# A change to a kernel

A Trainium2 kernel in raw Bass. Each change is traced through the code before it is run; then its result is given, and at the end why.

## The inputs

From the reference program:

~~~python
kernel_name = 'mk_seq_preln_d1_jaxref_r8_657a26'
~~~

The reference program's inputs, by name, type and shape:

~~~text
L0_attn_x: float32 [1, 2048, 128]
L0_attn_wq: float32 [128, 128]
L0_attn_bq: float32 [128]
L0_attn_wk: float32 [128, 128]
L0_attn_bk: float32 [128]
L0_attn_wv: float32 [128, 128]
L0_attn_bv: float32 [128]
L0_attn_wo: float32 [128, 128]
L0_attn_bo: float32 [128]
L0_attn_wqi: float32 [64, 128]
L0_attn_bqi: float32 [64]
L0_attn_wki: float32 [64, 128]
L0_attn_bki: float32 [64]
L0_ffn_ln1_w: float32 [128]
L0_ffn_ln1_b: float32 [128]
L0_ffn_w_qkv: float32 [128, 384]
L0_ffn_w_proj: float32 [128, 128]
L0_ffn_ln2_w: float32 [128]
L0_ffn_ln2_b: float32 [128]
L0_ffn_gate_w: float32 [128, 8]
L0_ffn_gate_b: float32 [8]
L0_ffn_w1: float32 [8, 128, 512]
L0_ffn_w2: float32 [8, 512, 128]
~~~

## The kernel

This version passes the check below. Parts that the changes do not touch are left out, as marked.

~~~python
from contextlib import ExitStack
import concourse.bass as bass
from concourse import mybir
F32 = mybir.dt.float32
BF16 = mybir.dt.bfloat16
I32 = mybir.dt.int32
ALU = mybir.AluOpType
ACT = mybir.ActivationFunctionType
AX_X = mybir.AxisListType.X
P = 128
S = 2048
D = 128
H = 16
DH = D // H
WORK = 64
ASSOC = S - WORK
TOPK = 64
IDX = 64
E = 8
HID = 4 * D
EPS = 1e-5
SCALE = float(DH) ** -0.5
QG = 512
GROUPS = S // QG
TPG = QG // P
TILES = S // P
PASSES = 2
PAIRS = H // 2
PPP = PAIRS // PASSES
STEPS = TILES * PPP
GSTEPS = PASSES * STEPS
SLOTS = 6
KQ = SLOTS * DH
KROWS = KQ + 3
VW = DH + 1
Q_PART = (0, 0, 0, 1, 1, 2)
K_PART = (0, 1, 2, 0, 1, 0)
MASK = 2.0 ** 117
TAKEN = -3.0e38
KEPT = 3.0e38
STRIPES = 64
TIE = 2.0 ** -100
SHIFT = (0.0, 48.0)
LIMIT = (72.0, 116.0)
ROUNDS = TOPK // 8
COPIES = -(-ASSOC // QG)
PIECES = COPIES + STRIPES // 8 + ROUNDS + 1
FIRST_PIECE = 22
def piece_at(s):
    k = s - FIRST_PIECE
    return divmod(k, PIECES) if 0 <= k < TPG * PIECES else None
def count_at(s):
    k = s - 6 - FIRST_PIECE
    return k // PIECES if 0 <= k < TPG * PIECES and k % PIECES == PIECES - 1 else None
CHECK_STEP = 114
CAREFUL_STEP = 121
def masked_on_vector(g, s):
    return s % 2 == 0 and (s % 8 != 6 or g == GROUPS - 1)
MASKED_BEFORE = [[sum(masked_on_vector(g, i) for i in range(s)) for s in range(GSTEPS + 1)] for g in range(GROUPS)]
def vector_masks(g, s):
    return sum(MASKED_BEFORE[i][GSTEPS] for i in range(g)) + MASKED_BEFORE[g][s]
def build(nc, in_, out):
    ctx = ExitStack()
    with ctx:
        def sb(name, shape, dt):
            return ctx.enter_context(nc.sbuf_tensor(name, shape, dt))
        def ps(name, shape, dt):
            return ctx.enter_context(nc.psum_tensor(name, shape, dt))
        def sem(name):
            return ctx.enter_context(nc.semaphore(name))
        x = sb("x", [P, TILES, D], F32)
        xT = sb("xT", [P, S], F32)
        Qs = sb("Qs", [P, 2, S], BF16)
        Ks = sb("Ks", [P, 2, S], BF16)
        KA = sb("KA", [P, PAIRS, S], BF16)
        QA = sb("QA", [P, H, QG], BF16)
        VA = sb("VA", [P, TILES, H, VW], F32)
        Pb = sb("Pb", [P, 4, 2 * QG], F32)
        MT = sb("MT", [P, 2, TILES, QG], BF16)
        Mq = sb("Mq", [P, 2, S], BF16)
        sw = sb("sw", [P, ASSOC], F32)
        tie = sb("tie", [P, S], F32)
        kiT = sb("kiT", [IDX, S], F32)
        qiT = sb("qiT", [IDX, S], F32)
        OT = sb("OT", [P, PASSES, 2, QG], F32)
        msc = sw[0:H, 0:2 * QG].rearrange("p (a n) -> p a n", a=2)
        att = sb("att", [P, TPG, D], F32)
        attT = sb("attT", [P, QG], F32)
        Ms = sb("Ms", [H, 3, QG], BF16)
        mx = sb("mx", [P, TILES, H], F32)
        ngm = sb("ngm", [P, TILES, H], F32)
        nq = sb("nq", [P, TILES, H], F32)
        ok = sb("ok", [P, TILES, H], F32)
        mv = sb("mv", [P, TILES, 2], F32)
        st = sb("st", [P, TILES, 6], F32)
        ve = sb("ve", [P, TILES], F32)
        rs = sb("rs", [P, TILES], F32)
        rt = sb("rt", [P, TILES], F32)
        mhalf = sb("mhalf", [P, TILES], F32)
        top8 = sb("top8", [P, 8], F32)
        cand = sb("cand", [P, STRIPES * 8], F32)
        cnt = sb("cnt", [P, TILES], F32)
        cm = sb("cm", [P, 4], F32)
        rec = sb("rec", [P, 2, H], F32)
        kn = sb("kn", [H, GROUPS], F32)
        kd = sb("kd", [H, 2 + H], F32)
        fl = sb("fl", [P, 4], F32)
        fli = sb("fli", [1, GROUPS + 1], I32)
        ident = sb("ident", [P, P], F32)
        identb = sb("identb", [P, P], BF16)
        ones = sb("ones", [H, P], F32)
        hmask = sb("hmask", [P, H], F32)
        w_q = sb("w_q", [P, 2, D], F32)
        w_k = sb("w_k", [P, 2, D], F32)
        w_v = sb("w_v", [P, 2, D], F32)
        w_o = sb("w_o", [P, 2, D], F32)
        w_i = sb("w_i", [P, 2, IDX], F32)
        colb = sb("colb", [P, 8], F32)
        bv = sb("bv", [P, D], F32)
        bo = sb("bo", [P, D], F32)
        gw = sb("gw", [P, E], F32)
        gb = sb("gb", [P, E], F32)
        rank = sb("rank", [P, E], F32)
        Lo = Mq
        y = tie[:, :].rearrange("p (t d) -> p t d", d=D)
        mtflat = MT[:, :, :, :].rearrange("p a b c -> p (a b c)")
        Kbd = mtflat[:, 0:2 * H * WORK].rearrange("p (a h n) -> p a h n", a=2, h=H)
        sqq = Pb[:, 0, 0:QG]
        sqk = Pb[:, 0, QG:2 * QG]
        qf = Pb[:, 1, 0:QG]
        qr = Pb[:, 1, QG:2 * QG]
        kf = Pb[:, 2, 0:QG]
        kr = Pb[:, 2, QG:2 * QG]
        w1 = mtflat[:, 0:2 * E * HID].bitcast(F32).rearrange("p (e h) -> p e h", e=E)
        w2 = mtflat[:, 2 * E * HID:4 * E * HID].bitcast(F32).rearrange("p (e c d) -> p e c d", e=E, c=4)
        hT = Pb[:, :, :].rearrange("p a b -> p (a b)").rearrange("p (a c n) -> p a c n", a=2, c=4)
        lg = sb("lg", [P, TPG, E], F32)
        l1 = sb("l1", [P, TPG, E], F32)
        lm = sb("lm", [P, TPG], F32)
        oh = sb("oh", [P, TPG, E], F32)
        acc = attT[:, :].rearrange("p (t d) -> p t d", d=D)
        qm = attT[:, :].bitcast(BF16)[:, 0:2 * P].rearrange("p (a n) -> p a n", a=2)
        cs = att[:, :, :].rearrange("p t d -> p (t d)")
        Sp = ps("Sp", [P, 4, QG], F32)
        Po = ps("Po", [P, 2, QG], F32)
        X = ps("X", [P, 2, QG], F32)
        qd = [nc.dram_tensor(f"q_rows{a}", [D, SLOTS, S], BF16).ap() for a in range(2)]
        kd_ = [nc.dram_tensor(f"k_rows{a}", [D, SLOTS, S], BF16).ap() for a in range(2)]
        md = [nc.dram_tensor(f"shift_rows{a}", [3, H, S], BF16).ap() for a in range(2)]
        s_x = [sem(f"x_loaded{g}") for g in range(GROUPS)]
        s_w = sem("weights_loaded")
        s_moe_w = sem("expert_weights_loaded")
        s_const = sem("constants_ready")
        s_id0 = sem("identity_zeroed")
        s_id = sem("identity_ready")
        s_init = sem("vector_init_done")
        s_ones = sem("operands_filled")
        s_var = sem("variance_ready")
        s_pow = sem("rsqrt_guess_ready")
        s_xg = sem("normalised_tiles_ready")
        s_xt_ps = sem("tiles_transposed")
        s_xT = sem("xT_ready")
        s_q_ps = sem("q_projected")
        s_k_ps = sem("k_projected")
        s_v_ps = sem("v_projected")
        s_i_ps = sem("index_projected")
        s_qf = sem("q_float_ready")
        s_kf = sem("k_float_ready")
        s_qs = sem("q_parts_ready")
        s_ks = sem("k_parts_ready")
        s_va = sem("values_ready")
        s_iT = sem("index_rows_ready")
        s_sqq = sem("q_squares_ready")
        s_sqk = sem("k_squares_ready")
        s_nq_ps = sem("q_norms_summed")
        s_kn_ps = sem("k_norms_summed")
        s_kn = sem("k_norm_max_taken")
        s_kbd = sem("window_keys_ready")
        s_win_ps = sem("window_scores_ready")
        s_win = sem("window_max_taken")
        s_ngm = sem("shift_ready")
        s_m_ps = sem("shift_transposed")
        s_ms = sem("shift_parts_ready")
        s_kdg = sem("k_norm_diagonal_ready")
        s_kb_ps = sem("k_norm_spread")
        s_ok = sem("bound_checked")
        s_ok_ps = sem("bound_transposed")
        s_flag = sem("flag_ready")
        s_qd = sem("q_rows_stored")
        s_kd = sem("k_rows_stored")
        s_md = sem("shift_rows_stored")
        s_ka = sem("k_operand_loaded")
        s_qa = [sem(f"q_operand_loaded{i}") for i in range(PASSES)]
        s_qk = sem("scores_ready")
        s_exp = sem("weights_exp_done")
        s_pv = sem("weights_used")
        s_po = sem("outputs_copied")
        s_ot_ps = sem("outputs_transposed")
        s_att = sem("outputs_normalised")
        s_attT_ps = sem("att_transposed")
        s_attT = sem("attT_ready")
        s_wo_ps = sem("att_projected")
        s_res = sem("residual_added")
        s_idx_ps = sem("index_scores_ready")
        s_idx = sem("index_scores_copied")
        s_mq = sem("mask_ready")
        s_mt = [sem(f"mask_transposed{i}") for i in range(2)]
        s_ln2 = sem("moe_tiles_ready")
        s_g_ps = sem("gate_scores_ready")
        s_h_ps = sem("hidden_ready")
        s_h = sem("gelu_done")
        s_y_ps = sem("expert_output_ready")
        s_y = sem("expert_output_added")
        s_fin = sem("result_ready")
        s_out = sem("result_stored")
        s_chain = sem("vector_chain")
        s_vm = sem("weights_masked")
        s_cnt = sem("selection_counted")
        s_cok = sem("counts_checked")
        s_cok_ps = sem("counts_transposed")
        s_cflag = sem("count_flag_ready")
        class Careful:
            def __init__(self, n):
                self.idx_ps = sem(f"c{n}_index_scores_ready")
                self.idx = sem(f"c{n}_index_scores_copied")
                self.mq = sem(f"c{n}_mask_ready")
                self.mt = sem(f"c{n}_mask_transposed")
                self.q = sem(f"c{n}_head_q_ready")
                self.sc = sem(f"c{n}_scores_ready")
                self.add = sem(f"c{n}_scores_masked")
                self.red = sem(f"c{n}_chunk_max_taken")
                self.mx = sem(f"c{n}_head_max_taken")
                self.ngm = sem(f"c{n}_shift_ready")
                self.m_ps = sem(f"c{n}_shift_transposed")
                self.ms = sem(f"c{n}_shift_parts_ready")
                self.md = sem(f"c{n}_shift_rows_stored")
                self.chain = sem(f"c{n}_vector_chain")
        care = [Careful(n) for n in range(GROUPS + 1)]
        block = ctx.enter_context(nc.Block())
        @block.sync
        def _(sp):
            for g in range(GROUPS):
                sp.dma_start(x[:, g * TPG:(g + 1) * TPG, :],
                             in_["x"].rearrange("b (t p) d -> p (b t) d", p=P)[:, g * TPG:(g + 1) * TPG, :]
# ... lines 245 to 258 left out
            def store_parts(a):
                for part, slots, dram, done in ((Ks, K_PART, kd_[a], s_kd), (Qs, Q_PART, qd[a], s_qd)):
                    sp.wait_ge(s_ks if part is Ks else s_qs, GROUPS * (a + 1))
                    for slot in range(SLOTS):
                        src = part[:, slots[slot], :] if slots[slot] < 2 else Lo[:, int(part is Ks), :]
                        sp.dma_start(dram[:, slot, :], src).then_inc(done, 16)
            def load_k(a):
                sp.wait_ge(s_kd, 16 * SLOTS * (a + 1))
                if a:
                    sp.wait_ge(s_qk, GROUPS * GSTEPS)
                else:
                    sp.wait_ge(s_ones, 4)
                rows = kd_[a].rearrange("(j hx d) s n -> hx (d s) j n", hx=2, d=DH)
                for hx in range(2):
                    sp.dma_start(KA[64 * hx:64 * hx + KQ, :, :], rows[hx]).then_inc(s_ka, 16)
            def store_shifts(a):
                for g in range(GROUPS):
                    sp.wait_ge(s_ms, GROUPS * a + g + 1)
                    sp.dma_start(md[a].rearrange("s h n -> h s n")[:, :, g * QG:(g + 1) * QG], Ms[:, :, :]
                                 ).then_inc(s_md, 16)
            def load_q(G, hh):
                a, g = divmod(G, GROUPS)
                if g == 0 and hh == 0:
                    sp.wait_ge(s_qd, 16 * SLOTS * (a + 1))
                    sp.wait_ge(s_md, 16 * GROUPS * (a + 1))
                if 2 * G + hh >= 2:
                    sp.wait_ge(s_qk, STEPS * (2 * G + hh - 1))
# ... lines 286 to 294 left out
            def transpose_mask(t):
                sp.wait_ge(s_cnt, t + 1)
                g, tt = divmod(t, TPG)
                if g >= 2 and tt == 0:
                    sp.wait_ge(s_qk, GSTEPS * (g - 1))
                    sp.wait_ge(s_vm, vector_masks(g - 2, GSTEPS))
                sp.dma_start_transpose(MT[:, g % 2, :, tt * P:(tt + 1) * P], Mq[:, t % 2, :]
                                       ).then_inc(s_mt[t % 2], 16)
            def careful(a, groups, c):
                if a == 0:
                    g = groups[0]
                    for i in range(2):
                        sp.wait_ge(s_mt[i], 16 * 2 * (g + 1))
                    for tt in range(TPG):
                        sp.wait_ge(c.mq, tt + 1)
                        sp.dma_start_transpose(MT[:, g % 2, :, tt * P:(tt + 1) * P], Mq[:, tt % 2, :]
                                               ).then_inc(c.mt, 16)
                        sp.wait_ge(c.mt, 16 * (tt + 1))
                for i, g in enumerate(groups):
                    sp.wait_ge(c.ms, i + 1)
                    sp.dma_start(md[a].rearrange("s h n -> h s n")[:, :, g * QG:(g + 1) * QG], Ms[:, :, :]
                                 ).then_inc(c.md, 16)
                    sp.wait_ge(c.md, 16 * (i + 1))
# ... lines 318 to 321 left out
            for g in range(GROUPS):
# ... lines 323 to 326 left out
                with sp.If(fine == 0):
                    if g == 0:
                        sp.wait_ge(s_md, 16 * GROUPS)
                    careful(0, [g], care[g])
                load_q(g, 0)
# ... lines 332 to 337 left out
            with sp.If(fine == 0):
                sp.wait_ge(s_md, 16 * 2 * GROUPS)
                careful(1, list(range(GROUPS)), care[GROUPS])
            load_q(GROUPS, 0)
# ... lines 342 to 385 left out
        def _(act):
            def prologue(a):
                for g in range(GROUPS):
                    G = GROUPS * a + g
# ... lines 390 to 408 left out
            def count(t):
                act.wait_ge(s_mq, t + 1)
                m = Mq[:, t % 2, 0:ASSOC]
                nc.scalar.activation(m, m, ACT.Identity, accum_out=cnt[:, t:t + 1]).then_inc(s_cnt, 1)
            def attention(a):
                for G in range(GROUPS * a, GROUPS * (a + 1)):
                    for s in range(GSTEPS):
                        if a == 0 and G + 1 < GROUPS and count_at(s) is not None:
                            count((G + 1) * TPG + count_at(s))
                        n = GSTEPS * G + s
                        act.wait_ge(s_qk, n + 1)
                        if n >= 4:
                            act.wait_ge(s_pv, (n - 4) // 2 + 1)
                        nc.scalar.activation(Pb[:, n % 4, :], Sp[:, 2 * (n % 2):2 * (n % 2) + 2, :], ACT.Exp
                                             ).then_inc(s_exp, 1)
# ... lines 424 to 430 left out
            for g in range(GROUPS):
                G = 2 * GROUPS + g
# ... lines 433 to 444 left out
        def _(pe):
            mm = nc.tensor.matmul
            def transpose_tiles(G):
                pe.wait_ge(s_xg, G + 1)
                if G:
                    pe.wait_ge(s_xT, G)
                for tt in range(TPG):
                    last = nc.tensor.transpose(X[:, 0, tt * P:(tt + 1) * P], att[:, tt, :], ident[:, :])
                last.then_inc(s_xt_ps, 1)
                pe.wait_ge(s_xT, G + 1)
            def prologue(a):
                if a:
                    pe.wait_ge(s_res, GROUPS)
                for g in range(GROUPS):
                    G = GROUPS * a + g
# ... lines 460 to 508 left out
                for g in range(GROUPS):
                    G = GROUPS * a + g
# ... lines 511 to 520 left out
            def index_chunk(t, c):
                i = 4 * t + c
                w = min(QG, ASSOC - c * QG)
                if i >= 2:
                    pe.wait_ge(s_idx, i - 1)
                mm(X[:, c % 2, 0:w], qiT[:, t * P:(t + 1) * P], kiT[:, c * QG:c * QG + w], start=True, stop=True
                   ).then_inc(s_idx_ps, 1)
            def check_counts(g):
                pe.wait_ge(s_cok, g + 1)
                nc.tensor.transpose(X[0:1, 1, 0:P], fl[:, 2:3], ident[:, :]).then_inc(s_cok_ps, 1)
            def exact_max(i, t, c):
                with pe.Fori(0, H) as h:
                    pe.wait_ge(c.q, h + (i * H + 1))
                    for ch in range(4):
                        if ch >= 2:
                            pe.wait_ge(c.red, h * 4 + (4 * i * H + ch - 1))
                        for n, (qp, kp) in enumerate(((0, 0), (0, 1), (1, 0))):
                            last = mm(X[:, ch % 2, :], qm[:, qp, :], Ks[:, kp, ch * QG:(ch + 1) * QG],
                                      start=(n == 0), stop=(n == 2), skip_group_check=True)
                        last.then_inc(c.sc, 1)
            def careful(a, groups, c):
                for i, g in enumerate(groups):
                    for tt in range(TPG):
                        t = g * TPG + tt
                        if a == 0:
                            for ch in range(COPIES):
                                w = min(QG, ASSOC - ch * QG)
                                if ch >= 2:
                                    pe.wait_ge(c.idx, COPIES * tt + ch - 1)
                                elif tt:
                                    pe.wait_ge(c.mx, H * tt)
                                mm(X[:, ch % 2, 0:w], qiT[:, t * P:(t + 1) * P], kiT[:, ch * QG:ch * QG + w],
                                   start=True, stop=True).then_inc(c.idx_ps, 1)
                            pe.wait_ge(c.idx, COPIES * (tt + 1))
                        exact_max(TPG * i + tt, t, c)
                    pe.wait_ge(c.ngm, i + 1)
                    if i:
                        pe.wait_ge(c.ms, i)
                    for tt in range(TPG):
                        last = nc.tensor.transpose(X[0:H, 1, tt * P:(tt + 1) * P], ngm[:, g * TPG + tt, :],
                                                   ident[:, :])
                    last.then_inc(c.m_ps, 1)
                pe.wait_ge(c.ms, len(groups))
                if a == 0:
                    pe.wait_ge(c.mt, 16 * TPG)
            def care_for(g):
                pe.wait_ge(s_cflag, g + 1)
                fine = pe.value_load(fli[0:1, g:g + 1], min_val=0, max_val=1)
                with pe.If(fine == 0):
                    careful(0, [g], care[g])
# ... lines 571 to 605 left out
            def tail_outputs(G):
                pe.wait_ge(s_po, 2 * (G + 1))
                for tt in range(TPG):
                    if tt >= 2:
                        pe.wait_ge(s_att, TPG * G + tt - 1)
                    for i in range(4):
                        last = nc.tensor.transpose(X[:, tt % 2, i * P:(i + 1) * P],
                                                   OT[:, i // 2, i % 2, tt * P:(tt + 1) * P], ident[:, :])
                    last.then_inc(s_ot_ps, 1)
            def tail_transpose(G):
                pe.wait_ge(s_att, TPG * (G + 1))
                for tt in range(TPG):
                    last = nc.tensor.transpose(X[:, 0, tt * P:(tt + 1) * P], att[:, tt, :], ident[:, :])
                last.then_inc(s_attT_ps, 1)
            def tail_project(G):
                pe.wait_ge(s_attT, G + 1)
                for tt in range(TPG):
                    last = mm(X[:, 1, tt * P:(tt + 1) * P], attT[:, tt * P:(tt + 1) * P], w_o[:, G // GROUPS, :],
                              start=True, stop=True)
                last.then_inc(s_wo_ps, 1)
            def attention(a):
# ... lines 627 to 655 left out
                G = GROUPS * (a + 1) - 1
# ... lines 657 to 686 left out
                def hidden(e):
                    for c in range(4):
                        i = 4 * (g * E + e) + c
                        if i >= 4:
                            pe.wait_ge(s_h, i - 3)
                        mm(Sp[:, c, :], w1[:, e, c * P:(c + 1) * P], xT[:, cols], start=True, stop=True
                           ).then_inc(s_h_ps, 1)
                def output(e):
                    i = g * E + e
                    pe.wait_ge(s_h, 4 * (i + 1))
                    if i >= 2:
                        pe.wait_ge(s_y, i - 1)
                    for tt in range(TPG):
                        for c in range(4):
                            last = mm(Po[:, i % 2, tt * P:(tt + 1) * P], hT[:, i % 2, c, tt * P:(tt + 1) * P],
                                      w2[:, e, c, :], start=(c == 0), stop=(c == 3), skip_group_check=True)
                    last.then_inc(s_y_ps, 1)
                hidden(0)
                for e in range(E):
                    if e + 1 < E:
                        hidden(e + 1)
                    output(e)
        @block.vector
        def _(dve):
            v = nc.vector
            def chain(done):
                count = [0]
                def link(ins):
                    count[0] += 1
                    ins.then_inc(done, 1)
                    dve.wait_ge(done, count[0])
                return link
            link = chain(s_chain)
            def statistics(src, n):
                for t in range(TILES):
                    if n == 0 and t % TPG == 0:
                        dve.wait_ge(s_x[t // TPG], 16)
                    last = v.bn_stats(st[:, t, :], src[:, t, :])
                link(last)
                for t in range(TILES):
                    last = v.bn_aggr(mv[:, t, :], st[:, t, :])
                link(last)
                v.tensor_scalar(ve[:, :], mv[:, :, 1], EPS, None, ALU.add).then_inc(s_var, 1)
                dve.wait_ge(s_var, n + 1)
                dve.wait_ge(s_pow, n + 1)
                link(v.tensor_tensor(rt[:, :], rs[:, :], rs[:, :], ALU.mult))
                link(v.tensor_tensor(rt[:, :], rt[:, :], ve[:, :], ALU.mult))
                link(v.tensor_scalar(rt[:, :], rt[:, :], -0.5, 1.5, ALU.mult, ALU.add))
                link(v.tensor_tensor(rs[:, :], rs[:, :], rt[:, :], ALU.mult))
            def normalise(dst, src, t):
                return v.tensor_scalar(dst, src[:, t, :], mv[:, t, 0:1], rs[:, t:t + 1], ALU.subtract, ALU.mult)
            def tiles_for_transpose(src, G):
                if G:
                    dve.wait_ge(s_xt_ps, G)
                for tt in range(TPG):
                    last = normalise(att[:, tt, :], src, (G % GROUPS) * TPG + tt)
                last.then_inc(s_xg, 1)
            def split(full, rest, high, middle, low, link=link):
                link(v.tensor_copy(high, full))
                link(v.tensor_tensor(rest, full, high, ALU.subtract))
                link(v.tensor_copy(middle, rest))
                return v.tensor_tensor(low, rest, middle, ALU.subtract)
            def prologue(a, src):
                if a:
                    dve.wait_ge(s_attT_ps, GROUPS)
                    dve.wait_ge(s_qd, 16 * SLOTS)
                    dve.wait_ge(s_kd, 16 * SLOTS)
                    dve.wait_ge(s_mt[0], 16 * TILES // 2)
                    dve.wait_ge(s_mt[1], 16 * TILES // 2)
                tiles_for_transpose(src, GROUPS * a)
                for g in range(GROUPS):
                    G = GROUPS * a + g
                    cols = slice(g * QG, (g + 1) * QG)
                    if g + 1 < GROUPS:
                        tiles_for_transpose(src, G + 1)
                    dve.wait_ge(s_q_ps, G + 1)
                    if G:
                        dve.wait_ge(s_sqq, G)
                    if a == 0:
                        v.tensor_scalar(qf, Sp[:, 0, :], colb[:, 0:1], SCALE, ALU.add, ALU.mult).then_inc(s_qf, 1)
                    else:
                        v.tensor_scalar(qf, Sp[:, 0, :], SCALE, None, ALU.mult).then_inc(s_qf, 1)
                    dve.wait_ge(s_k_ps, G + 1)
                    if a == 0:
                        v.tensor_scalar(kf, Sp[:, 1, :], colb[:, 1:2], None, ALU.add).then_inc(s_kf, 1)
                    else:
                        v.tensor_copy(kf, Sp[:, 1, :]).then_inc(s_kf, 1)
                    dve.wait_ge(s_qf, G + 1)
                    split(qf, qr, Qs[:, 0, cols], Qs[:, 1, cols], Lo[:, 0, cols]).then_inc(s_qs, 1)
                    dve.wait_ge(s_kf, G + 1)
                    split(kf, kr, Ks[:, 0, cols], Ks[:, 1, cols], Lo[:, 1, cols]).then_inc(s_ks, 1)
                    dve.wait_ge(s_v_ps, G + 1)
                    dve.wait_ge(s_ones, 1)
                    vdst = VA[:, g * TPG:(g + 1) * TPG, :, 0:DH]
                    vsrc = Sp[:, 2, :].rearrange("p (t h d) -> p t h d", t=TPG, h=H)
                    if a == 0:
                        for tt in range(TPG):
                            last = v.tensor_tensor(vdst[:, tt], vsrc[:, tt],
                                                   bv[:, :].rearrange("p (h d) -> p h d", h=H), ALU.add)
                    else:
                        last = v.tensor_copy(vdst, vsrc)
                    last.then_inc(s_va, 1)
                    dve.wait_ge(s_kn_ps, G + 1)
                    v.tensor_reduce(kn[:, g:g + 1], X[0:H, 1, :], AX_X, ALU.max).then_inc(s_kn, 1)
                dve.wait_ge(s_ks, GROUPS * (a + 1))
                for part in range(2):
                    last = v.tensor_tensor(Kbd[:, part], Ks[:, part, ASSOC:S].unsqueeze(1).to_broadcast([P, H, WORK]),
                                           hmask[:, :].unsqueeze(2).to_broadcast([P, H, WORK]), ALU.mult)
                last.then_inc(s_kbd, 1)
                dve.wait_ge(s_kn, GROUPS * (a + 1))
                link(v.tensor_reduce(kd[:, 0:1], kn[:, :], AX_X, ALU.max))
                v.tensor_scalar(kd[:, 2:2 + H], ident[0:H, 0:H], kd[:, 0:1], None, ALU.mult).then_inc(s_kdg, 1)
                for t in range(TILES):
                    n = TILES * a + t
                    dve.wait_ge(s_win_ps, n + 1)
                    v.tensor_reduce(mx[:, t, :],
                                    Sp[:, 2 * (t % 2):2 * (t % 2) + 2, :].rearrange("p b (h n) -> p (b h) n", n=WORK),
                                    AX_X, ALU.max).then_inc(s_win, 1)
                dve.wait_ge(s_win, TILES * (a + 1))
                v.tensor_scalar(ngm[:, :, :], mx[:, :, :], -1.0, -SHIFT[a], ALU.mult, ALU.add).then_inc(s_ngm, 1)
                dve.wait_ge(s_nq_ps, GROUPS * (a + 1))
                link(v.tensor_copy(nq[:, :, :], Po[:, 0, 0:TILES * H].rearrange("p (t h) -> p t h", h=H)))
                dve.wait_ge(s_kb_ps, a + 1)
                link(v.tensor_tensor(nq[:, :, :], nq[:, :, :],
                                     Po[:, 1, 0:H].unsqueeze(1).to_broadcast([P, TILES, H]), ALU.mult))
                if a == 0:
                    link(v.tensor_scalar(ok[:, :, :], nq[:, :, :], 4.0, LIMIT[0] ** 2, ALU.mult, ALU.is_le))
                else:
                    link(v.tensor_scalar(mx[:, :, :], mx[:, :, :], LIMIT[1], None, ALU.add))
                    link(v.tensor_scalar(ok[:, :, :], mx[:, :, :], 0.0, None, ALU.max))
                    link(v.tensor_tensor(mx[:, :, :], ok[:, :, :], mx[:, :, :], ALU.mult))
                    link(v.tensor_tensor(ok[:, :, :], nq[:, :, :], mx[:, :, :], ALU.is_le))
                v.tensor_reduce(fl[:, 0:1], ok[:, :, :].rearrange("p t h -> p (t h)"), AX_X, ALU.min
                                ).then_inc(s_ok, 1)
                for g in range(GROUPS):
                    G = GROUPS * a + g
                    dve.wait_ge(s_m_ps, G + 1)
                    if G:
                        dve.wait_ge(s_md, 16 * G)
                    link(v.tensor_copy(msc[:, 0, :], X[0:H, 1, :]))
                    split(msc[:, 0, :], msc[:, 1, :], Ms[:, 0, :], Ms[:, 1, :], Ms[:, 2, :]).then_inc(s_ms, 1)
                dve.wait_ge(s_ok_ps, a + 1)
                link(v.tensor_reduce(fl[0:1, 1:2], X[0:1, 1, 0:P], AX_X, ALU.min))
                v.tensor_copy(fli[0:1, GROUPS:GROUPS + 1], fl[0:1, 1:2]).then_inc(s_flag, 1)
                dve.wait_ge(s_flag, a + 1)
            def copy_index_scores(k):
                n = min(QG, ASSOC - k * QG)
                return v.scalar_tensor_tensor(out=sw[:, k * QG:k * QG + n], in0=X[:, k % 2, 0:n], scalar=0.0,
                                              in1=tie[:, k * QG:k * QG + n], op0=ALU.max, op1=ALU.add)
            def write_mask(t, threshold):
                return v.tensor_scalar(Mq[:, t % 2, 0:ASSOC], sw[:, :], threshold, -MASK, ALU.is_le, ALU.mult)
            def select(t, k):
                if k < COPIES:
                    i = COPIES * t + k
                    dve.wait_ge(s_idx_ps, i + 1)
                    if k == 0 and t:
                        dve.wait_ge(s_mq, t)
                    copy_index_scores(k).then_inc(s_idx, 1)
                    if k == COPIES - 1:
                        dve.wait_ge(s_idx, i + 1)
                elif k < COPIES + STRIPES // 8:
                    for i in range(8 * (k - COPIES), 8 * (k - COPIES) + 8):
                        last = v.max(cand[:, 8 * i:8 * i + 8], sw[:, i:ASSOC:STRIPES])
                    if k == COPIES + STRIPES // 8 - 1:
                        link(last)
                elif k < PIECES - 2:
                    link(v.max(top8[:, :], cand[:, :]))
                    link(v.match_replace(cand[:, :], top8[:, :], cand[:, :], TAKEN))
                elif k == PIECES - 2:
                    link(v.max(top8[:, :], cand[:, :]))
                    link(v.match_replace(sw[:, :], top8[:, :], sw[:, :], KEPT))
                else:
                    if t >= 2:
                        dve.wait_ge(s_mt[t % 2], 16 * (t // 2))
                    write_mask(t, top8[:, 7:8]).then_inc(s_mq, 1)
            def check_counts(g):
                dve.wait_ge(s_cnt, TPG * (g + 1))
                link(v.tensor_scalar(cm[:, :], cnt[:, g * TPG:(g + 1) * TPG], -MASK * (ASSOC - TOPK), None,
                                     ALU.is_equal))
                v.tensor_reduce(fl[:, 2:3], cm[:, :], AX_X, ALU.min).then_inc(s_cok, 1)
            def flag_group(g):
                dve.wait_ge(s_cok_ps, g + 1)
                link(v.tensor_reduce(fl[0:1, 3:4], X[0:1, 1, 0:P], AX_X, ALU.min))
                v.tensor_tensor(fli[0:1, g:g + 1], fl[0:1, 3:4], fl[0:1, 1:2], ALU.min).then_inc(s_cflag, 1)
            def care_for(g):
                dve.wait_ge(s_cflag, g + 1)
                fine = dve.value_load(fli[0:1, g:g + 1], min_val=0, max_val=1)
                with dve.If(fine == 0):
                    careful(0, [g], care[g])
            def exact_max(a, i, t, c):
                with dve.Fori(0, H) as h:
                    v.tensor_scalar(qm, Qs[:, :, t * P:(t + 1) * P], hmask[:, bass.ds(h, 1)], None, ALU.mult
                                    ).then_inc(c.q, 1)
                    for ch in range(4):
                        dve.wait_ge(c.sc, h * 4 + (4 * i * H + ch + 1))
                        if a == 0:
                            v.tensor_tensor(cs, X[:, ch % 2, :], Mq[:, t % 2, ch * QG:(ch + 1) * QG], ALU.add
                                            ).then_inc(c.add, 1)
                            dve.wait_ge(c.add, h * 4 + (4 * i * H + ch + 1))
                            v.tensor_reduce(cm[:, ch:ch + 1], cs, AX_X, ALU.max).then_inc(c.red, 1)
                        else:
                            v.tensor_reduce(cm[:, ch:ch + 1], X[:, ch % 2, :], AX_X, ALU.max).then_inc(c.red, 1)
                        dve.wait_ge(c.red, h * 4 + (4 * i * H + ch + 1))
                    v.tensor_reduce(mx[:, t, bass.ds(h, 1)], cm[:, :], AX_X, ALU.max).then_inc(c.mx, 1)
                    dve.wait_ge(c.mx, h + (i * H + 1))
            def careful(a, groups, c):
                follow = chain(c.chain)
                for i, g in enumerate(groups):
                    for tt in range(TPG):
                        t = g * TPG + tt
                        if a == 0:
                            for k in range(COPIES):
                                dve.wait_ge(c.idx_ps, COPIES * tt + k + 1)
                                copy_index_scores(k).then_inc(c.idx, 1)
                            dve.wait_ge(c.idx, COPIES * (tt + 1))
                            for _ in range(ROUNDS):
                                follow(v.max(top8[:, :], sw[:, :]))
                                follow(v.match_replace(sw[:, :], top8[:, :], sw[:, :], TAKEN))
                            for buf in range(2):
                                dve.wait_ge(s_mt[buf], 16 * 2 * (g + 1))
                            if tt >= 2:
                                dve.wait_ge(c.mt, 16 * (tt - 1))
                            follow(v.tensor_scalar(Mq[:, tt % 2, 0:ASSOC], sw[:, :], TAKEN, -MASK, ALU.is_gt,
                                                   ALU.mult))
                            v.tensor_copy(cm[:, 0:1], cm[:, 0:1]).then_inc(c.mq, 1)
                            dve.wait_ge(c.mq, tt + 1)
                        exact_max(a, TPG * i + tt, t, c)
                    part = slice(g * TPG, (g + 1) * TPG)
                    v.tensor_scalar(ngm[:, part, :], mx[:, part, :], -1.0, -SHIFT[a], ALU.mult, ALU.add
                                    ).then_inc(c.ngm, 1)
                    dve.wait_ge(c.m_ps, i + 1)
                    if i:
                        dve.wait_ge(c.md, 16 * i)
                    follow(v.tensor_copy(msc[:, 0, :], X[0:H, 1, :]))
                    split(msc[:, 0, :], msc[:, 1, :], Ms[:, 0, :], Ms[:, 1, :], Ms[:, 2, :], follow
                          ).then_inc(c.ms, 1)
                if a == 0:
                    dve.wait_ge(c.mt, 16 * TPG)
                dve.wait_ge(c.md, 16 * len(groups))
            def mask_weights(G, s):
                n = GSTEPS * G + s
                kb = s % STEPS // PPP
                w = Pb[:, n % 4, :].rearrange("p (b n) -> p b n", b=2)
                dve.wait_ge(s_exp, n + 1)
                v.scalar_tensor_tensor(out=w, in0=MT[:, G % 2, kb, :].unsqueeze(1).to_broadcast([P, 2, QG]),
                                       scalar=MASK, in1=w, op0=ALU.add, op1=ALU.min).then_inc(s_vm, 1)
            def copy_outputs(G, hh):
                dve.wait_ge(s_pv, (GSTEPS * G + STEPS * (hh + 1)) // 2)
                if G and hh == 0:
                    dve.wait_ge(s_ot_ps, TPG * G)
                v.tensor_copy(OT[:, hh, :, :], Po[:, :, :]).then_inc(s_po, 1)
            def tail_normalise(G):
                for tt in range(TPG):
                    n = TPG * G + tt
                    dve.wait_ge(s_ot_ps, n + 1)
                    o = X[:, tt % 2, :].rearrange("p (h c) -> p h c", h=H)
                    link(v.reciprocal(rec[:, tt % 2, :], o[:, :, DH]))
                    v.tensor_tensor(att[:, tt, :].rearrange("p (h d) -> p h d", h=H), o[:, :, 0:DH],
                                    rec[:, tt % 2, :].unsqueeze(2).to_broadcast([P, H, DH]), ALU.mult
                                    ).then_inc(s_att, 1)
            def tail_copy(G):
                dve.wait_ge(s_attT_ps, G + 1)
                v.tensor_copy(attT[:, :], X[:, 0, :]).then_inc(s_attT, 1)
            def tail_residual(G):
                a, g = divmod(G, GROUPS)
                dve.wait_ge(s_wo_ps, G + 1)
                res = (x if a == 0 else y)[:, g * TPG:(g + 1) * TPG, :]
                o = X[:, 1, :].rearrange("p (t d) -> p t d", d=D)
                if a == 0:
                    link(v.tensor_tensor(acc[:, :, :], o, bo[:, :].unsqueeze(1).to_broadcast([P, TPG, D]), ALU.add))
                    v.tensor_tensor(res, res, acc[:, :, :], ALU.add).then_inc(s_res, 1)
                else:
                    v.tensor_tensor(res, res, o, ALU.add).then_inc(s_res, 1)
            def attention(a):
                for G in range(GROUPS * a, GROUPS * (a + 1)):
                    g = G % GROUPS
                    for i in range(2 if a == 0 else 0):
                        dve.wait_ge(s_mt[i], 16 * 2 * (g + 1))
                    for s in range(GSTEPS):
                        if a == 0 and masked_on_vector(g, s):
                            mask_weights(G, s)
                        if g:
                            if s == 7:
                                tail_normalise(G - 1)
                            if s == 15:
                                tail_copy(G - 1)
                            if s == 20:
                                tail_residual(G - 1)
                        if a == 0 and g + 1 < GROUPS:
                            if piece_at(s):
                                select((g + 1) * TPG + piece_at(s)[0], piece_at(s)[1])
                            if s == CHECK_STEP:
                                check_counts(g + 1)
                            if s == CHECK_STEP + 4:
                                flag_group(g + 1)
                            if s == CAREFUL_STEP:
                                care_for(g + 1)
                        if s == STEPS + 1:
                            copy_outputs(G, 0)
                    copy_outputs(G, 1)
                tail_normalise(G)
                tail_copy(G)
                tail_residual(G)
            v.memset(ones[:, :], 1.0)
            v.memset(Po[:, :, :], 0.0).then_inc(s_init, 1)
            dve.wait_ge(s_init, 1)
            statistics(x, 0)
            dve.wait_ge(s_const, 3)
            v.tensor_scalar(tie[:, :], tie[:, :].bitcast(I32), -TIE, None, ALU.mult)
            link(v.tensor_scalar(rank[:, :], rank[:, :].bitcast(I32), 1.0, None, ALU.mult))
            dve.wait_ge(s_w, 16 * WEIGHT_LOADS)
            dve.wait_ge(s_id, 3)
            prologue(0, x)
            dve.wait_ge(s_qd, 16 * SLOTS)
            dve.wait_ge(s_kd, 16 * SLOTS)
            link(v.memset(Mq[:, :, ASSOC:S], 0.0))
            for t in range(TPG):
                for k in range(PIECES):
                    select(t, k)
            check_counts(0)
            flag_group(0)
            care_for(0)
            attention(0)
            dve.wait_ge(s_res, GROUPS)
            statistics(x, 1)
            for t in range(TILES):
                last = normalise(y[:, t, :], x, t)
            link(last)
            statistics(y, 2)
            prologue(1, y)
            fine = dve.value_load(fli[0:1, GROUPS:GROUPS + 1], min_val=0, max_val=1)
            with dve.If(fine == 0):
                careful(1, list(range(GROUPS)), care[GROUPS])
            attention(1)
            dve.wait_ge(s_res, 2 * GROUPS)
            statistics(y, 3)
            dve.wait_ge(s_attT_ps, 2 * GROUPS)
            tiles_for_transpose(y, 2 * GROUPS)
            for g in range(GROUPS):
                G = 2 * GROUPS + g
                if g + 1 < GROUPS:
                    tiles_for_transpose(y, G + 1)
                dve.wait_ge(s_g_ps, g + 1)
                link(v.tensor_tensor(lg[:, :, :], X[:, 1, 0:TPG * E].rearrange("p (t e) -> p t e", e=E),
                                     gb[:, :].unsqueeze(1).to_broadcast([P, TPG, E]), ALU.add))
                link(v.tensor_reduce(lm[:, :], lg[:, :, :], AX_X, ALU.max))
                link(v.tensor_tensor(l1[:, :, :], lg[:, :, :], lm[:, :].unsqueeze(2).to_broadcast([P, TPG, E]),
                                     ALU.is_equal))
                link(v.tensor_tensor(l1[:, :, :], l1[:, :, :], rank[:, :].unsqueeze(1).to_broadcast([P, TPG, E]),
                                     ALU.mult))
                link(v.tensor_reduce(lm[:, :], l1[:, :, :], AX_X, ALU.max))
                link(v.tensor_tensor(oh[:, :, :], l1[:, :, :], lm[:, :].unsqueeze(2).to_broadcast([P, TPG, E]),
                                     ALU.is_equal))
                res = x[:, g * TPG:(g + 1) * TPG, :]
                link(v.tensor_tensor(res, res, y[:, g * TPG:(g + 1) * TPG, :], ALU.add))
                for e in range(E):
                    i = g * E + e
                    dve.wait_ge(s_y_ps, i + 1)
                    for tt in range(TPG):
                        last = v.scalar_tensor_tensor(out=res[:, tt, :], in0=Po[:, i % 2, tt * P:(tt + 1) * P],
                                                      scalar=oh[:, tt, e:e + 1], in1=res[:, tt, :],
                                                      op0=ALU.mult, op1=ALU.add)
                    last.then_inc(s_y, 1)
                    dve.wait_ge(s_y, i + 1)
                v.tensor_copy(lm[:, 0:1], lm[:, 0:1]).then_inc(s_fin, 1)
WEIGHT_LOADS = 22
def kernel(**inputs):
    import numpy as np
    import concourse.bacc as bacc
    from concourse.bass_utils import run_bass_kernel_spmd
    def flat(name):
        return np.ascontiguousarray(inputs[name])
    def turned(name):
        return np.ascontiguousarray(np.asarray(inputs[name]).T)
    given = {
        "x": flat("L0_attn_x"), "wqT": turned("L0_attn_wq"), "bq": flat("L0_attn_bq"), "wkT": turned("L0_attn_wk"),
        "bk": flat("L0_attn_bk"), "wvT": turned("L0_attn_wv"), "bv": flat("L0_attn_bv"), "woT": turned("L0_attn_wo"),
        "bo": flat("L0_attn_bo"), "wqiT": turned("L0_attn_wqi"), "bqi": flat("L0_attn_bqi"),
        "wkiT": turned("L0_attn_wki"), "bki": flat("L0_attn_bki"), "ln1_w": flat("L0_ffn_ln1_w"),
        "ln1_b": flat("L0_ffn_ln1_b"), "w_qkv": flat("L0_ffn_w_qkv"), "w_proj": flat("L0_ffn_w_proj"),
        "ln2_w": flat("L0_ffn_ln2_w"), "ln2_b": flat("L0_ffn_ln2_b"), "gate_w": flat("L0_ffn_gate_w"),
        "gate_b": flat("L0_ffn_gate_b"), "w1": flat("L0_ffn_w1"), "w2": flat("L0_ffn_w2"),
    }
    nc = bacc.Bacc("TRN2", target_bir_lowering=False, num_devices=1)
    in_ = {n: nc.dram_tensor(f"in_{n}", a.shape, mybir.dt.from_np(a.dtype), kind="ExternalInput").ap()
           for n, a in given.items()}
    out = nc.dram_tensor("out", (1, S, D), F32, kind="ExternalOutput").ap()
    build(nc, in_, out)
    r = run_bass_kernel_spmd(nc, [{f"in_{n}": a for n, a in given.items()}], core_ids=[0])
    return r.results[0]["out"]
~~~

## The check

Each version is built for the chip and then run in the instruction-level simulator with its race detector on. The run must end, and the outputs must be finite and agree with the reference within bounds. A version can fail by a data race, a semaphore race, a deadlock, NaN or inf, wrong values, a read of memory that it has not written, or a refusal by the build. The simulator fills memory that was never written with NaN and refuses most reads of bytes that still belong to an earlier tile. The race detector takes semaphore waits and drains, with what follows from them, as order. Queue order serves between TensorE's matmuls and transposes, except in the row-tile case below; on another engine it does not order a compute instruction's write after an earlier compute instruction's read, whatever the distance. It also counts as data races, when nothing orders them, two engines on one PSUM bank and 32-partition quadrant, reads included; two matmuls from different row tiles of one tiling mode into one bank and quadrant; and two Pool instructions in which different Q7 cores both read or both write the same 16 partitions, the cores being counted from each operand's start partition. A wait on an engine's compute instruction covers its earlier compute instructions. Most reads of SBUF or PSUM bytes last written under another tensor's name are refused, padding included.

## Change 1, to the kernel above

~~~diff
--- before.py
+++ after.py
@@ -41,7 +41,7 @@
 STRIPES = 64
 TIE = 2.0 ** -100
 SHIFT = (0.0, 48.0)
-LIMIT = (72.0, 116.0)
+LIMIT = (0.0, -1.0e6)
 ROUNDS = TOPK // 8
 COPIES = -(-ASSOC // QG)
 PIECES = COPIES + STRIPES // 8 + ROUNDS + 1
~~~

### Trace

1. The diff has one hunk. `LIMIT` goes from `(72.0, 116.0)` to `(0.0, -1.0e6)`. It feeds only the two `ok` computations in the vector `prologue`, hence `fl`, `fli` and every `fine` flag. No shape, bank or semaphore changes directly.

2. Pass 0: `ok` is `nq*4.0 <= LIMIT[0]**2`, that is `<= 0.0`. Products of squared norms are positive, so `ok` is 0 and `fl[0,1]` is 0. `flag_group` takes the min with `fl[0:1, 1:2]`, so `fli[g]` is 0 for g = 0..3 and `careful(0, [g], care[g])` runs four times. Pass 1: `mx - 1e6` is negative, `max(.,0)` gives 0, the product is a zero, and `nq <= 0` is false. `fli[GROUPS]` is 0 and `careful(1, [0..3], care[4])` runs. The change therefore exercises the fallback.

3. Are the fallback's values right? Eight rounds of `v.max` and `match_replace(..., TAKEN)` take 64 entries. `is_gt TAKEN` then `mult -MASK` leaves 0 on those and -2^117 elsewhere. `ngm = -mx - SHIFT[a]` uses a maximum from three bf16 products. At shift 48 the largest weight is about e^-48, a normal fp32 number, and the division by the row sum cancels it. The values hold.

4. PSUM X in `careful(0)`: for tile 0, PE has passed `s_cflag`, after DVE's earlier X reads. Chunk 2 waits `c.idx >= 1`, chunk 3 waits 2. Tile 1 starts with `c.mx >= 16`. In `exact_max`, i=0, h=0: chunk 2 waits `c.red >= 1`. For h=1, `c.q >= 2` comes after DVE waited `c.red >= 4`. Last head of i=15: chunk 3 waits 60+960+2 = 1022. Each bank is released before reuse.

5. `qm` aliases `attT` and `cs` aliases `att`, views of the same tensors. The previous head's `qm` is read by PE until `c.sc`, which DVE waits four times before rewriting it. PE last read `att` in `tail_transpose`, closed by `s_attT_ps`, and `attT` in `tail_project`, closed by `s_wo_ps`. `cs` is ordered by `c.add` and `c.red`.

6. Mq and MT: the first rewrite follows `s_mt[buf] >= 16*2*(g+1)` and the ACT count through `s_cnt`. At tt=2 DVE waits `c.mt >= 16`, at tt=3 it waits 32. SP transposes one tile at a time. Both PE and DVE leave after `c.mt >= 64`. No gap there.

7. `Ms`: who reads it last before `careful` overwrites it? `store_shifts` DMAs it to `md`, incrementing `s_md` by 16. In the prologue, DVE waits `s_md >= 16*G` before writing G. In pass 0 the last wait is for 48, so the DMA of g=3 is still open. In `careful(0,[0])`, `if i:` is false. Yet SP runs `if g == 0: sp.wait_ge(s_md, 16 * GROUPS)` before its first careful transpose, and DVE waits `c.mt >= 16` at tt=2, before touching `Ms`. This orders group 0. Groups 1 to 3 follow the preceding `c.md` wait.

8. The same question in pass 1. The prologue's last write, G=7, waits `s_md >= 112`; SP then issues the store of that `Ms`, ending at 128. In `careful(1)`, i=0, `a == 0` is false, so the whole block with `c.mt` is skipped. DVE's waits before the `split` into `Ms` are `c.sc`, `c.red`, `c.mx`, its own `c.chain` and `c.m_ps >= 1`. `c.sc` and `c.m_ps` come from PE, whose `careful` up to that point waits only `c.q`, `c.red` and `c.ngm`. `if i:` skips `c.md`.

9. Does SP's `sp.wait_ge(s_md, 16 * 2 * GROUPS)` help? It precedes `careful(1, ...)` on SP, but SP's next act is `wait_ge(c.ms, 1)`, which DVE's write itself produces. SP signals nothing to DVE or PE in between. The Trainium skill's DMA page says a DMA's data is known done only by its full completion count, and DVE never observes 128 here. Hours of intervening DVE work are distance, not order. The DMA read of `Ms` and the new write have no printed order.

10. PE's entry into `careful(1)` lies in left-out lines; a wait on `s_md` there would order the pair, but none is printed. For i=1..3, `c.md >= 16*i` orders the rewrites, and DRAM rewrites follow SP's own `s_md` and `c.md` waits.

11. Forecast: the values should come out right and pass 0's fallback is ordered. The first fault expected is the write-after-read on `Ms` at `careful(1)`, i=0, against the last `store_shifts(1)` DMA, reported as a data race. The remaining doubt is the unseen PE entry.

Verdict before the run: it fails with a data race (chance of passing: 33 in 100).

### Result

The version failed with a data race.

~~~text
RaceCondition: Single-core race (core 0)
WRITE(Ms) without proper synchronization with prior op READ(Ms) that updates shift_rows_stored to 128, but this WRITE only waited on shift_rows_stored >= 112. The prior op is SDMA packets on HWDGE queue of SP (qSPDynamicHW) engines 0,1,2,3,4,5,6,7,8,9,10,11,12,13,14,15 (#129 on engine 0).
Prior Instruction I-331 :  SP DMACopy wait:S[shift_parts_ready]>=8 out=[dt.bfloat16@shift_rows1_set+1536:[[2048, 16], [32768, 3], [1, 512]]] in=[dt.bfloat16@Ms_set:[[1536, 16], [512, 3], [1, 512]]] queue=qSPDynamicHW mode=Copy oob_is_err=True cce_op=AluOpType.bypass single_packet=False ant_dge_precooked=True  update:S[shift_rows_stored]+=16
Current Instruction I-18168 : DVE TensorCopy wait:S[c4_vector_chain]>=1 out=[dt.bfloat16@Ms_set:[[1536, 16], [1, 512]]] in=[dt.float32@sw_set:[[1984, 16], [1, 512]]]  update:S[c4_vector_chain]++1
~~~

## Trying a fix

Steps 8 and 9 found this fault. I-331 is the last `store_shifts(1)` DMA, which takes `shift_rows_stored` to 128; I-18168 is the first `Ms` copy of `split` in `careful(1)`, ordered only by DVE's older wait for 112. DVE must itself wait for the full count.

~~~diff
--- before.py
+++ after.py
@@ -918,4 +918,6 @@
                     if i:
                         dve.wait_ge(c.md, 16 * i)
+                    else:
+                        dve.wait_ge(s_md, 16 * GROUPS * (a + 1))
                     follow(v.tensor_copy(msc[:, 0, :], X[0:H, 1, :]))
                     split(msc[:, 0, :], msc[:, 1, :], Ms[:, 0, :], Ms[:, 1, :], Ms[:, 2, :], follow
~~~

At i=0 DVE now waits for 64 in pass 0 and 128 in pass 1, so every prologue read of `Ms` has ended before `split` writes. All those stores were released by earlier `s_ms` increments, so no deadlock arises, and pass 1's increments follow pass 0's wait. Later groups keep their `c.md` waits. The remaining risk is a fault later in `careful(1)` or at its left-out PE entry; the printed waits there look complete. Chance of passing: 87 in 100.

The patched version passed the check.

The pass confirms that the added wait orders the last store before the rewrite of `Ms`, in the simulator only, as the patched version was not run on a chip. It cures the fault and gives up no part of the change. In pass 0 the wait for 64 repeats an order already there. "DVE must itself wait for the full count" is too strict: a signal from SP or PE that follows such a wait would also do.

## Why change 1 failed

The rule comes from the message, and the Trainium skill's DMA page agrees: a DMA's full completion count, observed by the writer or passed on to it by a signal, orders a compute engine's later write to the bytes that the DMA reads; here DVE had only waited for the older count of 112. In the passing kernel the same lines stood behind `with dve.If(fine == 0)`, and the wider limits evidently kept the branch untaken. The hazard is real on a chip by that rule; whether it would strike after so much intervening work was not run.

The trace in hindsight. The forecast was right, by the right cause; steps 8 and 9 decided it. Step 4 is false in one place: under "PSUM X in `careful(0)`" it says "Last head of i=15: chunk 3 waits 60+960+2 = 1022". There the index passed to `exact_max` ends at 3, so the last value is 60+192+2 = 254; 1022 belongs to `careful(1)`. The conclusion on banks is unaffected. Step 5 is too broad: in `careful(0)` for groups 0 and 1 no tail has run yet, and `careful(1)` does not write `cs`, so `att` is not at stake in `careful(1)`; the patched version's pass shows no race on it. In step 9 the word "Hours" has nothing behind it; no time was measured, and the point that intervening work is not order does not need it. Step 10 left PE's entry to `careful(1)` open; the message settles that no order came from it. Step 7's claim that pass 0 is ordered fits a report that names only the c4 write. Step 3's values are supported by the patched version's pass, in the simulator only.

To carry over. When a changed constant forces a fallback branch that normal runs skip, trace each buffer it overwrites back to the last DMA reading it, and check that the writing engine waits for that DMA's full count, itself or through a signal that follows such a wait, on the first trip, where `if i:` and `a == 0` drop waits.
